# A change to a kernel

A Trainium2 kernel in raw Bass. Each change is traced through the code before it is run; then its result is given, and at the end why.

## The inputs

From the reference program:

~~~python
kernel_name = 'mk_recurrent_d2_jaxref_r8_f5b4fe'
~~~

The reference program's inputs, by name, type and shape:

~~~text
L0_attn_hidden_states: float32 [8, 256, 256]
L0_attn_Wq: float32 [3072, 256]
L0_attn_Wk: float32 [3072, 256]
L0_attn_Wv: float32 [2048, 256]
L0_attn_Wo: float32 [256, 2048]
L0_ffn_wq_gate: int32 [704, 256]
L0_ffn_s_gate: float32 [704]
L0_ffn_wq_up: int32 [704, 256]
L0_ffn_s_up: float32 [704]
L0_ffn_wq_down: int32 [256, 704]
L0_ffn_s_down: float32 [256]
L1_attn_w_qkv: float32 [768, 256]
L1_attn_q_norm_w: float32 [16]
L1_attn_k_norm_w: float32 [16]
L1_attn_w_proj: float32 [256, 256]
L1_attn_b_proj: float32 [256]
L1_ffn_router_w: float32 [8, 256]
L1_ffn_gate_w: float32 [8, 256, 176]
L1_ffn_up_w: float32 [8, 256, 176]
L1_ffn_down_w: float32 [8, 176, 256]
L1_ffn_s_gate_w: float32 [256, 352]
L1_ffn_s_gate_b: float32 [352]
L1_ffn_s_up_w: float32 [256, 352]
L1_ffn_s_up_b: float32 [352]
L1_ffn_s_down_w: float32 [352, 256]
L1_ffn_s_down_b: float32 [256]
~~~

## The kernel

This version passes the check below. Parts that the changes do not touch are left out, as marked.

~~~python
from contextlib import ExitStack
import math
import concourse.bass as bass
from concourse import mybir
F32 = mybir.dt.float32
F32R = mybir.dt.float32r
I32 = mybir.dt.int32
ALU = mybir.AluOpType
ACT = mybir.ActivationFunctionType
AX = mybir.AxisListType
P = 128
D = 256
KC = D // P
NTOK, SEQ, BATCH = 2048, 256, 8
NT = NTOK // P
STEP = 512
NSTEP = NTOK // STEP
TT = STEP // P
# ... lines 19 to 21 left out
HALF = DR // 2
# ... lines 23 to 36 left out
TB = SEQ // P
# ... lines 38 to 40 left out
NCHUNK, CHUNK = 10, 512
# ... lines 42 to 49 left out
class Names:
# ... lines 51 to 54 left out
    def ps(self, name, shape=(P, 512)):
        return self.ctx.enter_context(self.nc.psum_tensor(self.prefix + name, list(shape), F32))
# ... lines 57 to 68 left out
class Shared0:
    def __init__(self, nc, ctx):
        n = Names(nc, ctx, "s0_")
        self.tab = n.sb("tab", [P, 4, SEQ])
        self.xs = n.sb("xs", [P, 2, 2, KC, STEP], F32R)
class Shared1:
    def __init__(self, nc, ctx, sh):
        n = Names(nc, ctx, "s1_")
        self.w = sh.wh[:, 0:6 * D * KC].rearrange("p (q c n) -> p q c n", q=2, c=KC)
        self.pt = sh.wh[:, 6 * D * KC:W_END].rearrange("p (r q n) -> p r q n", r=2, q=2)
# ... lines 79 to 99 left out
def norm_rows(dve, l1, rows):
    for t in range(TB):
        i = dve.tensor_scalar(l1.xt[:, t, :], rows[:, t, :], l1.mv[:, t, 0:1], l1.tmp[:, t:t + 1], ALU.subtract, ALU.mult)
    return i
def stage_first(nc, a, sh, s0, xn_dram, g_dram, wgu_dram, wd_dram, w1_dram, wp_dram):
# ... lines 105 to 107 left out
    NHID, NRAW, NSPLIT = 3, 4, 3
# ... lines 109 to 117 left out
    with ExitStack() as ctx:
# ... lines 119 to 128 left out
        hid = n.sb("hid", [P, NHID, 2, STEP], F32R)
# ... lines 130 to 133 left out
        T = [n.ps(f"turn{i}") for i in range(KC)]
        G = [n.ps(f"gate{i}") for i in range(2)]
        U = [n.ps(f"up{i}") for i in range(2)]
        Y = [n.ps(f"down{i}") for i in range(2)]
        S = {s: n.sem(s) for s in ("id_in", "own", "consts", "ve_ready", "rs_ready", "xn_ready", "turned", "xs_hi", "xs_lo",
                                   "scale_in", "sd_in", "padded", "w_hi", "w_lo", "d_hi", "d_lo", "nqk_raw", "up_full", "act_ready",
                                   "prod", "hid_hi", "hid_lo", "down_done", "y_ready", "y_act", "y_out",
                                   "const_in", "piece_hi", "piece_lo", "rw_hi", "const_done")}
# ... lines 142 to 149 left out
        def piece(i):
# ... lines 151 to 153 left out
            if kind == "g":
                at = slice(m * CHUNK, (m + 1) * CHUNK)
                return from_, sh.wh[:, at], sh.wl[:, at]
            to = split[:, OUT[i] % NSPLIT, :, 0:cols]
            return from_, to[:, 0], to[:, 1]
        with nc.Block() as block:
# ... lines 160 to 230 left out
            def _(pool):
# ... lines 232 to 237 left out
                for K in range(L):
# ... lines 239 to 241 left out
                    for i in PIECE_AT.get(K, []):
                        raw_, hi, lo = piece(i)
                        pool.wait_ge(S["piece_hi"], i + 1)
                        pool.tensor_tensor(lo, raw_, hi, ALU.subtract).then_inc(S["piece_lo"], 1)
# ... lines 246 to 252 left out
            def _(act):
                def weights_hi(k):
                    for i in range(2):
                        if k == 0:
                            act.wait_ge(w_in[i], 16)
                        act.activation(part(i, w[i][:, 0, :], k), part(i, raw[i][:, :], k), ACT.Copy, bias=-128.0).then_inc(S["w_hi"], 1)
                def down_hi(k):
                    if k == 0:
                        act.wait_ge(w_in[2], 32)
                    act.activation(part(2, w[2][:, 0, :], k), part(2, raw[2][:, :], k), ACT.Copy, bias=-128.0).then_inc(S["d_hi"], 1)
                def xs_hi(si):
# ... lines 264 to 267 left out
                    for c in range(KC):
                        act.wait_ge(S["turned"], KC * si + c + 1)
                        act.activation(xs[:, slot, 0, c, :], T[c][:, :], ACT.Copy).then_inc(S["xs_hi"], 1)
# ... lines 271 to 280 left out
                for K in range(L):
# ... lines 282 to 295 left out
                    if K >= NHID:
                        act.wait_ge(S["down_done"], K - NHID + 1)
                    act.activation(hid[:, K % NHID, 0, :], act_g[:, K % 2, :], ACT.Copy).then_inc(S["hid_hi"], 1)
                    for i in PIECE_AT.get(K, []):
# ... lines 300 to 303 left out
                        act.activation(hi, raw_, ACT.Copy).then_inc(S["piece_hi"], 1)
                    if K == 4:
                        act.wait_ge(S["const_in"], 96)
                        act.activation(sh.rw[:, 0, :, :], rr[:, :, :], ACT.Copy).then_inc(S["rw_hi"], 1)
                y_silu(NSTEP - 1)
            @block.vector
            def _(dve):
# ... lines 311 to 327 left out
                def norm_x(si):
# ... lines 329 to 336 left out
                    for t in range(TT):
                        i = dve.tensor_scalar(xn[:, si % 2, t, :], x[:, tiles + t, :], mv[:, t, 0:1], tmp[:, t:t + 1], ALU.subtract, ALU.mult)
                    i.then_inc(S["xn_ready"], 1)
                def xs_lo(si):
                    slot = STEPS[si] % 2
                    for c in range(KC):
                        dve.wait_ge(S["xs_hi"], KC * si + c + 1)
                        dve.tensor_tensor(xs[:, slot, 1, c, :], T[c][:, :], xs[:, slot, 0, c, :], ALU.subtract).then_inc(S["xs_lo"], 1)
                def low_part(i, k):
                    return dve.scalar_tensor_tensor(out=part(i, w[i][:, 1, :], k), in0=part(i, raw[i][:, :], k), scalar=-128.0,
                                                    in1=part(i, w[i][:, 0, :], k), op0=ALU.add, op1=ALU.subtract)
# ... lines 348 to 374 left out
                for K in range(L):
# ... lines 376 to 395 left out
                    dve.tensor_tensor(hid[:, K % NHID, 1, :], act_g[:, K % 2, :], hid[:, K % NHID, 0, :], ALU.subtract)\
                       .then_inc(S["hid_lo"], 1)
                    if K == 5:
                        dve.wait_ge(S["rw_hi"], 1)
                        dve.tensor_tensor(sh.rw[:, 1, :, :], rr[:, :, :], sh.rw[:, 0, :, :], ALU.subtract).then_inc(S["const_done"], 1)
# ... lines 401 to 403 left out
            def _(pe):
                def turn(si):
# ... lines 406 to 427 left out
                def down(K):
# ... lines 429 to 434 left out
                    for tt in range(TT):
                        o = Y[tt // 2][:, (tt % 2) * D:(tt % 2 + 1) * D]
                        hh, hl = (hid[:, K % NHID, q, tt * P:(tt + 1) * P] for q in range(2))
# ... lines 438 to 443 left out
                turn(0)
                for K in range(L):
                    si, k = divmod(K, HT)
                    up(K)
                    if k == 3 and si + 1 < NSTEP:
                        turn(si + 1)
# ... lines 450 to 453 left out
def stage_attention0(nc, a, sh, s0, l1, xn_dram, g_dram, w1_dram, wp_dram, wgu_dram):
    UN = 2 * HG
    N = NST * UN
    NJ = 4
    NRAW = 4
# ... lines 459 to 466 left out
        before = [(FIRST[u], own)] if 0 <= own < NST else []
        after = []
# ... lines 469 to 477 left out
    JOB = {job: i for i, job in enumerate(ORDER)}
# ... lines 479 to 500 left out
    MERGES = {(d, i): 2 * (d - LAST) + i for d in range(LAST, NST) for i in range(2)}
    NEEDS = {"rk0": C_RK, "rq0": C_RQ, "v0": C_V + 1, "q0": C_QK, "k0": C_QK + 1, "q2": C_QK + 2, "k2": C_QK + 3, "o0": C_O + 1}
    with ExitStack() as ctx:
        n_ = Names(nc, ctx, "a0_")
# ... lines 505 to 513 left out
        pr = n_.sb("pr", [P, 2, 2, SEQ])
        pt = n_.sb("pt", [P, 2, 2, 512], F32R)
        ot = n_.sb("ot", [P, 2, HG, STEP], F32R)
        nb, sm, ri = (n_.sb(s, [P, 2, 2]) for s in ("nb", "sm", "ri"))
        PJ = [n_.ps(f"job{i}") for i in range(NJ)]
        PS = [n_.ps(f"score{i}") for i in range(2)]
        PT = n_.ps("turn")
        PO = n_.ps("out")
# ... lines 522 to 524 left out
        S = {s: n_.sem(s) for s in (
            "w_hi", "w_lo", "job_full", "job_free", "job_hi", "rot_add", "rot_hi", "rot_lo", "score_full",
            "max_ready", "exp_ready", "sum_inv", "norm_ready", "turn_full", "turn_hi", "turn_free", "pv_done", "out_hi",
# ... lines 528 to 539 left out
        with nc.Block() as block:
            @block.sync
            def _(sp):
# ... lines 543 to 552 left out
                def stack_k(d, j):
# ... lines 554 to 556 left out
                    for part, copies in ((0, 2), (1, 1)):
                        for r in range(2):
                            for copy in range(copies):
                                at = HALF * (2 * copy + r)
                                sp.dma_start(sk[at:at + HALF, part, j, :].bitcast(F32),
                                             rot["k"][HALF * j:HALF * (j + 1), 2 * (1 - part) + r, :]).then_inc(kstack_in[j], 16)
                def stack_q(d, j):
# ... lines 564 to 566 left out
                    for part in range(2):
                        for r in range(2):
                            at = HALF * (2 * part + r)
                            sp.dma_start(sq[at:at + HALF, j, :].bitcast(F32),
                                         rot["q"][HALF * j:HALF * (j + 1), 2 * (1 - part) + r, :]).then_inc(qstack_in[j], 16)
                def load_rest(d, i):
# ... lines 573 to 577 left out
                    at = extra(d, i, 0) % NRAW
                    sp.dma_start(raw[:, at, :].rearrange("p (t d) -> p t d", t=2),
                                 a["x"][t * P:(t + 2) * P, :].rearrange("(t p) d -> p t d", p=P)).then_inc(raw_in[at], 16)
                    at += 1
                    sp.dma_start(raw[:, at, :], g_dram[d - LAST, :, i]).then_inc(raw_in[at], 16)
# ... lines 583 to 624 left out
            def _(pool):
                def rotate(d, q, i):
                    r = rot[q]
                    pool.wait_ge(S["job_free"], JOB[(f"r{q}1", d)] + 1)
                    pool.tensor_tensor(r[:, 0, :], r[:, 0, :], r[:, 2, :], ALU.subtract).then_inc(S["rot_add"], 1)
                    pool.tensor_tensor(r[:, 1, :], r[:, 1, :], r[:, 3, :], ALU.add).then_inc(S["rot_add"], 1)
                def rotate_lo(d, q, i):
                    r = rot[q]
                    pool.wait_ge(S["rot_hi"], 2 * d + i + 1)
                    pool.tensor_tensor(r[:, 0:2, :].bitcast(F32R), r[:, 0:2, :], r[:, 2:4, :],
                                       ALU.subtract).then_inc(S["rot_lo"], 1)
                def normalise(n):
                    pool.wait_ge(S["sum_inv"], n + 1)
                    e = pr[:, n % 2]
                    pool.tensor_tensor(e, e, ri[:, n % 2, :].unsqueeze(2).broadcast_to([P, 2, SEQ]), ALU.mult)\
                        .then_inc(S["norm_ready"], 1)
                def merge(d, i):
                    acc = sacc[:, (d - LAST) * TT + 2 * i:(d - LAST) * TT + 2 * i + 2, :]
                    k, at = MERGES[d, i], extra(d, i, 0) % NRAW
                    xg = [raw[:, at + j, :].rearrange("p (t d) -> p t d", t=2) for j in range(2)]
                    for j in range(2):
                        pool.wait_ge(raw_in[at + j], 16 * (extra(d, i, j) // NRAW + 1))
# ... lines 647 to 655 left out
                for st, u in SLOTS:
# ... lines 657 to 663 left out
                    if (st, u) in CHUNK_AT:
                        i = CHUNK_AT[st, u]
                        at = slice(CHUNK * (i % NCHUNK), CHUNK * (i % NCHUNK + 1))
                        pool.wait_ge(S["w_hi"], i + 1)
                        pool.tensor_tensor(wl[:, at], raw[:, i % NRAW, :], wh[:, at], ALU.subtract).then_inc(S["w_lo"], 1)
# ... lines 669 to 674 left out
            def _(act):
                def job_hi(job):
                    name, _ = job
                    if name[0] in "qkv":
                        act.wait_ge(S["job_full"], JOB[job] + 1)
                        act.activation(target(job)[0], PJ[JOB[job] % NJ][:, :], ACT.Copy,
                                       scale=SCALE0 if name[0] == "q" else 1.0).then_inc(S["job_hi"], 1)
                def rot_hi(d, q, i):
                    act.wait_ge(S["rot_add"], 4 * d + 2 * i + 2)
                    act.activation(rot[q][:, 2:4, :].bitcast(F32R), rot[q][:, 0:2, :], ACT.Copy).then_inc(S["rot_hi"], 1)
                def exps(n):
                    act.wait_ge(S["max_ready"], n + 1)
                    if n >= 2:
                        act.wait_ge(S["turn_full"], n - 1)
                    for t in range(2):
                        i = act.activation(pr[:, n % 2, t, :], PS[n % 2][:, t * SEQ:(t + 1) * SEQ], ACT.Exp,
                                           bias=nb[:, n % 2, t:t + 1], accum_out=sm[:, n % 2, t:t + 1])
                    i.then_inc(S["exp_ready"], 1)
                def turn_hi(n):
                    act.wait_ge(S["turn_full"], n + 1)
                    if n >= 2:
                        act.wait_ge(S["pv_done"], n - 1)
                    act.activation(pt[:, n % 2, 0, :], PT[:, :], ACT.Copy).then_inc(S["turn_hi"], 1)
                def out_hi(n):
                    act.wait_ge(S["pv_done"], n + 1)
                    act.activation(ot[:, 0, n // 2 % HG, :], PO[:, :], ACT.Copy).then_inc(S["out_hi"], 1)
                for st, u in SLOTS:
# ... lines 702 to 712 left out
                    if 0 <= n < N:
                        turn_hi(n)
                    for job in second:
                        job_hi(job)
                    if (st, u) in CHUNK_AT:
# ... lines 718 to 720 left out
                        act.activation(wh[:, CHUNK * (i % NCHUNK):CHUNK * (i % NCHUNK + 1)], raw[:, i % NRAW, :], ACT.Copy)\
                           .then_inc(S["w_hi"], 1)
            @block.vector
            def _(dve):
                dve.memset(sk[DR:P, 1, :, :].bitcast(F32), 0.0).then_inc(S["zeroed"], 1)
                def job_out(job):
                    name, d = job
                    bank, i = PJ[JOB[job] % NJ], int(name[-1])
                    if name[0] == "r":
# ... lines 730 to 735 left out
                        for s in range(2):
                            m = dve.tensor_tensor(rot[q][:, 2 * half + s, :].rearrange("p (b n) -> p b n", b=2),
                                                  bank[:, :].rearrange("p (b n) -> p b n", b=2),
                                                  tab[:, 2 * "qk".index(q) + (s if half == 0 else 1 - s), :].unsqueeze(1)
                                                  .broadcast_to([P, 2, SEQ]), ALU.mult)
                        m.then_inc(S["job_free"], 1)
                    elif name[0] == "o":
                        dve.wait_ge(S["job_full"], JOB[job] + 1)
                        at = (d % NSTEP) * TT + 2 * i
                        acc = sacc[:, at:at + 2, :]
# ... lines 746 to 751 left out
                    else:
                        hi, lo = target(job)
                        dve.wait_ge(S["job_hi"], SPLIT[job] + 1)
                        if name[0] == "q":
                            dve.scalar_tensor_tensor(out=lo, in0=bank[:, :], scalar=SCALE0, in1=hi, op0=ALU.mult, op1=ALU.subtract)\
                               .then_inc(S["job_free"], 1)
                        else:
                            dve.tensor_tensor(lo, bank[:, :], hi, ALU.subtract).then_inc(S["job_free"], 1)
# ... lines 760 to 773 left out
                def rotate(d, q, i):
                    r = rot[q]
                    dve.wait_ge(S["job_free"], JOB[(f"r{q}1", d)] + 1)
                    dve.tensor_tensor(r[:, 0, :], r[:, 0, :], r[:, 2, :], ALU.subtract).then_inc(S["rot_add"], 1)
                    dve.tensor_tensor(r[:, 1, :], r[:, 1, :], r[:, 3, :], ALU.add).then_inc(S["rot_add"], 1)
                def rotate_lo(d, q, i):
                    r = rot[q]
                    dve.wait_ge(S["rot_hi"], 2 * d + i + 1)
                    dve.tensor_tensor(r[:, 0:2, :].bitcast(F32R), r[:, 0:2, :], r[:, 2:4, :],
                                       ALU.subtract).then_inc(S["rot_lo"], 1)
                for st, u in SLOTS:
# ... lines 785 to 794 left out
                    if 0 <= n - 2 < N and n % 2 == 1:
                        h = (n - 2) // 2
                        dve.wait_ge(S["out_hi"], h + 1)
                        dve.tensor_tensor(ot[:, 1, h % HG, :], PO[:, :], ot[:, 0, h % HG, :], ALU.subtract).then_inc(S["out_free"], 1)
# ... lines 799 to 803 left out
                    if 0 <= n < N:
                        dve.wait_ge(S["turn_hi"], n + 1)
                        dve.tensor_tensor(pt[:, n % 2, 1, :], PT[:, :], pt[:, n % 2, 0, :], ALU.subtract).then_inc(S["turn_free"], 1)
# ... lines 807 to 813 left out
            def _(pe):
                def do_job(job):
                    name, d = job
                    at = JOB[job]
                    if at >= NJ:
                        pe.wait_ge(S["job_free"], at - NJ + 1)
                    if name in NEEDS and d % NSTEP == 0 and d >= NSTEP:
                        pe.wait_ge(S["w_lo"], chunk_count(d // NSTEP, NEEDS[name]))
                    bank = PJ[at % NJ]
# ... lines 823 to 845 left out
                def scores(n):
# ... lines 847 to 855 left out
                    for t in range(2):
                        out = PS[n % 2][:, t * SEQ:(t + 1) * SEQ]
                        a, z = bb * SEQ + t * P, bb * SEQ
                        product(pe, out, (qn[:, h % 2, 0, a:a + P], qn[:, h % 2, 1, a:a + P]),
                                (kn[:, h % 2, 0, z:z + SEQ], kn[:, h % 2, 1, z:z + SEQ]), True, False)
                        pe.matmul(out, sq[:, h, a:a + P], sk[:, 0, h, z:z + SEQ], start=False, stop=False)
                        i = pe.matmul(out, sq[:, h, a:a + P], sk[:, 1, h, z:z + SEQ], start=False, stop=True)
                    i.then_inc(S["score_full"], 1)
                def turn(n):
                    pe.wait_ge(S["norm_ready"], n + 1)
                    if n >= 1:
                        pe.wait_ge(S["turn_free"], n)
                    for kc in range(2):
                        for t in range(2):
                            i = pe.transpose(PT[:, kc * SEQ + t * P:kc * SEQ + (t + 1) * P], pr[:, n % 2, t, kc * P:(kc + 1) * P],
                                             ident[:, :])
                    i.then_inc(S["turn_full"], 1)
                def values(n):
                    d, h, bb = n // UN, n % UN // 2, n % 2
                    pe.wait_ge(S["turn_free"], n + 1)
                    if bb == 0:
                        if n >= 2:
                            pe.wait_ge(S["out_free"], n // 2)
                        pe.wait_ge(S["job_free"], JOB["v3", d] + 1)
                    for kc in range(2):
                        vv = [v[:, d % 2, s, 2 * bb + kc, h * DV:(h + 1) * DV] for s in range(2)]
                        pp = [pt[:, n % 2, s, kc * SEQ:(kc + 1) * SEQ] for s in range(2)]
                        i = product(pe, PO[:, bb * SEQ:(bb + 1) * SEQ], vv, pp, kc == 0, kc == 1)
                    i.then_inc(S["pv_done"], 1)
                for st, u in SLOTS:
                    n = UN * st + u
                    first, second = slot_jobs(st, u)
                    if 0 <= n + 1 < N:
                        scores(n + 1)
                    for job in first:
                        do_job(job)
                    if 0 <= n < N:
                        turn(n)
                    for job in second:
                        do_job(job)
                    if 0 <= n - 1 < N:
                        values(n - 1)
def stage_layer1(nc, sh, l1, wgu_dram, wd_dram, ct_dram, out):
    N = BATCH * H1
    L = MT * NSTEP
    NJ, NPS, NSTK, NGU, ND, NCB, NHID = 3, 1, 3, 3, 3, 3, 3
    SLOTS = range(-H1, N + 5)
    T, Q, V, S_, P_, LOG, CMB, GU, DH = 4, 12, 12, 4, 12, 20, 4, 12, 6
    COST = {"T": T, "Q0": Q, "Q1": Q, "V": V, "P0": P_, "P1": P_, "L": LOG, "C": CMB, "G": GU, "U": GU, "D0": DH, "D1": DH}
    UNIT, SLOT_GOAL, EARLY_GOAL = 10, 30.6, 14
    def attn_jobs(n):
        b, u = divmod(n, H1)
        jobs = []
        if b + 1 < BATCH and u in (0, 1, 5):
            jobs.append((("Q0", "Q1", None, None, None, "V")[u], b + 1))
        if u == 3 and b + 2 < BATCH:
            jobs.append(("T", b + 2))
        if u in (3, 4) and b >= 1:
            jobs.append((f"P{u - 3}", b - 1))
        m, r = divmod(n + 4, H1)
        if r % 2 == 0 and 0 <= m < BATCH:
            jobs.append((f"S{r // 2}", m))
        s, r = divmod(n + 12, 2 * H1)
        if r in (0, 5) and 0 <= s < NSTEP:
            jobs.append(("L" if r == 0 else "C", s))
        return jobs
    def cost(job):
        return COST[job[0]] if job[0] in COST else S_
    PIECES = [x for K in range(L + 2) for x in (("G", K), ("D0", K - 2), ("U", K), ("D1", K - 2)) if x[1] >= 0 and not (K >= L and x[1] == K)]
    ITEMS, left, credit = {}, list(PIECES), 0.0
    for n in SLOTS:
        ITEMS[n] = attn_jobs(n)
        if n >= -12:
            credit += (SLOT_GOAL - UNIT if n >= 0 else EARLY_GOAL) - sum(cost(j) for j in ITEMS[n])
            while left and (credit >= cost(left[0]) / 2 or n == SLOTS[-1]):
                credit -= cost(left[0])
                ITEMS[n] = ITEMS[n] + [left.pop(0)]
    AT = {item: n for n in SLOTS for item in ITEMS[n]}
    ORDER = [("T", 0)] + [item for n in SLOTS for item in ITEMS[n] if item[0][0] != "D"]
    JOB = {item: i for i, item in enumerate(ORDER)}
    U_AT = {n: [K for K in range(L) if AT["U", K] == n] for n in SLOTS}
    HID_AT = {n: [K for K in range(L) if AT["U", K] + 1 == n] for n in SLOTS}
    SUM_AT = {AT["D1", MT * (s + 1) - 1] + 1: s for s in range(NSTEP)}
# ... lines 939 to 947 left out
        s, k = step_of(K)
        return s * ME + max(k - NSH, 0)
    def shared_before(K):
        s, k = step_of(K)
        return s * NSH + min(k, NSH)
    def experts(t):
        first, last = t * P // I1, (t * P + P - 1) // I1
        return [(e, max(e * I1 - t * P, 0), min((e + 1) * I1 - t * P, P)) for e in range(first, last + 1)]
    CB_COUNT, at = [], [0] * NCB
    for j in range(ME * NSTEP):
        at[j % NCB] += 16 * len(experts(j % ME))
        CB_COUNT.append(at[j % NCB])
    with ExitStack() as ctx:
        n_ = Names(nc, ctx, "l1_")
        x1, ident, w, wp, pt, wgu, xt = sh.x1, sh.ident, l1.w, l1.wp, l1.pt, l1.wgu, l1.xt
        s1 = n_.sb("s1", [P, 2, TT, D])
        xs = n_.sb("xs", [P, 2, 2, KC, STEP], F32R)
        qk, sqr = n_.sb("qk", [P, TB, 2 * D]), n_.sb("sqr", [P, TB, 2 * D])
        ss, rq, tq, three_halves = (n_.sb(s, [P, 4 * H1]) for s in ("ss", "rq", "tq", "three_halves"))
        stq, stk = n_.sb("stq", [P, TB, H1, 4, D1]), n_.sb("stk", [P, TB, H1, 4, D1])
        zq, sk = n_.sb("zq", [P, NSTK, 2, SEQ], F32R), n_.sb("sk", [P, NSTK, SEQ], F32R)
        vc = n_.sb("vc", [P, 2, TB, H1, D1], F32R)
        vp = n_.sb("vp", [P, TB, VG, VBLK], F32R)
        pr = n_.sb("pr", [P, 3, 2, SEQ])
        ot = n_.sb("ot", [P, 2, VG, SEQ], F32R)
        nb, sm, ri = (n_.sb(s, [P, 3, 2]) for s in ("nb", "sm", "ri"))
        gt, ga = n_.sb("gt", [P, 2, STEP]), n_.sb("ga", [P, 2, STEP])
        gz = n_.sb("gz", [P, STEP])
        hid = n_.sb("hid", [P, NHID, 2, STEP], F32R)
        wd = n_.sb("wd", [P, ND, 2, D], F32R)
        cb = n_.sb("cb", [P, NCB, STEP])
        lg, eq, oh, oh2 = (n_.sb(s, [P, TT, E]) for s in ("lg", "eq", "oh", "oh2"))
        m1 = n_.sb("m1", [P, TT])
        ct = n_.sb("ct", [E, STEP])
        y, yt = n_.sb("y", [P, 2, 2 * D]), n_.sb("yt", [P, 2, 2 * D])
        PJ = [n_.ps(f"job{i}") for i in range(NJ)]
        PS = [n_.ps(f"score{i}") for i in range(NPS)]
        PT = n_.ps("turn")
        PO = n_.ps("out")
        Y = [n_.ps(f"down{i}") for i in range(2)]
        job_free = [n_.sem(f"job_free{i}") for i in range(NJ)]
        gu_in = l1.gu_in
        d_in, cb_in = ([n_.sem(f"{s}_in{i}") for i in range(3)] for s in ("d", "cb"))
        ct_stored = [n_.sem(f"ct_stored{i}") for i in range(2)]
        S = {s: n_.sem(s) for s in (
            "own", "consts", "zeroed", "vp_zeroed", "job_full", "xs_hi", "v_hi", "spread",
            "sq_ready", "ms_ready", "newton", "scaled", "weighted", "k_hi", "q_hi", "k_lo", "q_lo",
            "score_full", "max_ready", "exp_ready", "sum_inv", "norm_ready", "turn_full", "turn_hi", "turn_free",
            "pv_done", "out_hi", "out_free", "tanh_ready", "gate_done", "cmul", "hid_hi", "hid_lo", "down_done",
            "lg_exp", "cm_ready", "y_ready", "y_tanh", "y_act", "gated", "merged", "stored")}
        def wait_free(engine, item):
            i = JOB[item]
            engine.wait_ge(job_free[i % NJ], i // NJ + 1)
        def wait_full(engine, item):
            engine.wait_ge(S["job_full"], JOB[item] + 1)
        def bank_of(item):
            return PJ[JOB[item] % NJ] if item in JOB else None
        def free_of(item):
            return job_free[JOB[item] % NJ]
        def tokens(m, t):
            at = (m % 2) * SEQ + t * P
            return slice(at, at + P)
        def heads(t, part, half):
            at = part * D + half * P
            return qk[:, t, at:at + P].rearrange("p (h d) -> p h d", d=D1).unsqueeze(2).broadcast_to([P, 8, 2, D1])
        def half_of(rows, t, half):
            return rows[:, t, 8 * half:8 * half + 8]
        def wait_merged(engine, s):
            engine.wait_ge(S["merged"], 2 * s + 2)
        with nc.Block() as block:
            @block.sync
            def _(sp):
                def load_gu(K):
                    if K >= NGU:
                        sp.wait_ge(S["job_full"], JOB["U", K - NGU] + 1)
                    sp.dma_start(wgu[:, K % NGU].bitcast(F32), wgu_dram[K % MT]).then_inc(gu_in[K % NGU], 16)
                def load_d(K):
                    if K >= ND:
                        sp.wait_ge(S["down_done"], 2 * (K - ND) + 2)
                    sp.dma_start(wd[:, K % ND].bitcast(F32), wd_dram[K % MT]).then_inc(d_in[K % ND], 16)
# ... lines 1028 to 1033 left out
                def load_cb(K):
                    s, k = step_of(K)
                    j = routed_before(K)
                    if j >= NCB:
                        sp.wait_ge(S["cmul"], j - NCB + 1)
                    for e, lo, hi in experts(k - NSH):
                        sp.dma_start(cb[lo:hi, j % NCB, :], ct_dram[s % 2, e:e + 1, :].broadcast_to([hi - lo, STEP]))\
                          .then_inc(cb_in[j % NCB], 16)
# ... lines 1042 to 1061 left out
            def _(pool):
# ... lines 1063 to 1065 left out
                def root_rms(m, i):
# ... lines 1067 to 1073 left out
                    pool.tensor_tensor(tq[:, :], three_halves[:, :], tq[:, :], ALU.subtract).then_inc(S["newton"], 1)
# ... lines 1075 to 1082 left out
                def q_lo(m, half, t):
                    pool.wait_ge(S["q_hi"], 4 * m + 2 * half + t + 1)
                    pool.tensor_tensor(half_of(stq, t, half)[:, :, 1::2, :].bitcast(F32R), heads(t, 0, half),
                                       half_of(stq, t, half)[:, :, 0::2, :], ALU.subtract).then_inc(S["q_lo"], 1)
# ... lines 1087 to 1098 left out
                def normalise(n):
                    pool.wait_ge(S["sum_inv"], n + 1)
                    e = pr[:, n % 3]
                    pool.tensor_tensor(e, e, ri[:, n % 3, :].unsqueeze(2).broadcast_to([P, 2, SEQ]), ALU.mult)\
                        .then_inc(S["norm_ready"], 1)
                def combine(K):
                    j = routed_before(K)
                    wait_free(pool, ("U", K))
                    pool.wait_ge(cb_in[j % NCB], CB_COUNT[j])
                    pool.tensor_tensor(ga[:, K % 2, :], ga[:, K % 2, :], cb[:, j % NCB, :], ALU.mult).then_inc(S["cmul"], 1)
                def hid_lo(K):
                    pool.wait_ge(S["hid_hi"], K + 1)
                    pool.tensor_tensor(hid[:, K % NHID, 1, :], ga[:, K % 2, :], hid[:, K % NHID, 0, :], ALU.subtract).then_inc(S["hid_lo"], 1)
# ... lines 1112 to 1116 left out
                def merge(s, i):
                    at = slice(s * TT + 2 * i, s * TT + 2 * i + 2)
                    yy = y[:, i, :].rearrange("p (t d) -> p t d", t=2)
                    pool.wait_ge(S["gated"], 2 * s + i + 1)
                    pool.tensor_tensor(x1[:, at, :], x1[:, at, :], yy, ALU.add).then_inc(S["merged"], 1)
# ... lines 1122 to 1153 left out
            def _(act):
                def job_out(item):
                    name, m = item
                    bank = bank_of(item)
                    if name == "T":
                        wait_full(act, item)
                        act.activation(xs[:, m // 2 % 2, 0, :, (m % 2) * SEQ:(m % 2 + 1) * SEQ],
                                       bank[:, :].rearrange("p (c n) -> p c n", c=KC), ACT.Copy).then_inc(S["xs_hi"], 1)
                    elif name == "V":
# ... lines 1163 to 1165 left out
                        act.activation(vc[:, 0].rearrange("p t h d -> p (t h d)"), bank[:, :], ACT.Copy).then_inc(S["v_hi"], 1)
# ... lines 1167 to 1171 left out
                    elif name[0] == "S":
                        pair = m * (H1 // 2) + int(name[1])
                        r = pair % NSTK
                        wait_full(act, item)
                        if pair >= NSTK:
                            act.wait_ge(S["score_full"], 2 * (pair - NSTK) + 2)
                        for h in range(2):
                            act.activation(zq[64 * h:64 * h + 64, r, h, :], bank[64 * h:64 * h + 64, 0:SEQ], ACT.Copy)
                        act.activation(sk[:, r, :], bank[:, SEQ:2 * SEQ], ACT.Copy).then_inc(free_of(item), 1)
                    elif name == "C":
                        wait_full(act, item)
                        if m >= 1:
                            act.wait_ge(ct_stored[(m - 1) % 2], 16 * ((m - 1) // 2 + 1))
                        act.activation(ct[:, :], bank[0:E, :], ACT.Copy, scale=0.5).then_inc(free_of(item), 1)
                    elif name == "G":
                        wait_full(act, item)
                        if m >= 2:
                            if is_shared(m - 2):
                                act.wait_ge(S["gate_done"], shared_before(m - 2) + 1)
                            else:
                                wait_free(act, ("G", m - 2))
                        if is_shared(m):
                            k = m % MT
                            if shared_before(m) >= 1:
                                act.wait_ge(S["gate_done"], shared_before(m))
                            act.activation(gz[:, :], bank[:, :], ACT.Identity, bias=sh.half_bias[:, k:k + 1], scale=0.5)
                            act.activation(gt[:, m % 2, :], bank[:, :], ACT.Tanh, bias=sh.half_bias[:, k:k + 1], scale=0.5)\
                               .then_inc(free_of(item), 1)
                        else:
                            act.activation(gt[:, m % 2, :], bank[:, :], ACT.Tanh, scale=0.5).then_inc(S["tanh_ready"], 1)
                def k_hi(m, half):
                    act.wait_ge(S["scaled"], m + 1)
                    if m >= 1:
                        wait_full(act, (f"S{4 * half + 3}", m - 1))
                    for t in range(TB):
                        act.activation(half_of(stk, t, half)[:, :, 0:2, :].bitcast(F32R), heads(t, 1, half), ACT.Copy)\
                           .then_inc(S["k_hi"], 1)
                def q_hi(m, half):
                    act.wait_ge(S["weighted"], m + 1)
                    if m >= 1:
                        wait_full(act, (f"S{4 * half + 3}", m - 1))
                    for t in range(TB):
                        act.activation(half_of(stq, t, half)[:, :, 0::2, :].bitcast(F32R), heads(t, 0, half), ACT.Copy)\
                           .then_inc(S["q_hi"], 1)
# ... lines 1216 to 1231 stand in the diff
                        wait_full(act, ("P1", g // VG - 1))
                    act.activation(ot[:, 0, g % VG, :], PO[:, 0:SEQ], ACT.Copy).then_inc(S["out_hi"], 1)
                def hid_hi(K):
                    if is_shared(K):
                        wait_free(act, ("U", K))
                    else:
                        act.wait_ge(S["cmul"], routed_before(K) + 1)
                    if K >= NHID:
                        act.wait_ge(S["down_done"], 2 * (K - NHID) + 2)
                    act.activation(hid[:, K % NHID, 0, :], ga[:, K % 2, :], ACT.Copy).then_inc(S["hid_hi"], 1)
                def y_tanh(s):
                    for i in range(2):
                        act.wait_ge(S["y_ready"], 2 * s + i + 1)
                        act.activation(yt[:, i, :], y[:, i, :], ACT.Tanh, scale=0.5).then_inc(S["y_tanh"], 1)
                job_out(("T", 0))
                for n in SLOTS:
                    b, u = divmod(n, H1)
                    s, r = divmod(n + 12, 2 * H1)
                    first, second = halves(n)
                    if 0 <= n - 2 < N:
                        turn_hi(n - 2)
                    if b + 1 < BATCH:
                        if u in (8, 11):
                            k_hi(b + 1, (u - 8) // 3)
                        if u in (9, 12):
                            q_hi(b + 1, (u - 9) // 3)
                    if r == 1 and 0 <= s < NSTEP:
                        wait_free(act, ("L", s))
                        act.activation(lg[:, :, :], lg[:, :, :], ACT.Exp).then_inc(S["lg_exp"], 1)
                    if n >= 6 and (n - 6) % 4 == 0 and (n - 6) // 4 < VG * BATCH:
                        out_hi((n - 6) // 4)
                    if 0 <= n + 1 < N:
                        exps(n + 1)
                    for item in first:
# ... lines 1266 to 1273 left out
            def _(dve):
# ... lines 1275 to 1287 left out
                def job_out(item):
                    name, m = item
                    bank = bank_of(item)
                    if name == "T":
                        at = slice((m % 2) * SEQ, (m % 2 + 1) * SEQ)
                        dve.wait_ge(S["xs_hi"], m + 1)
                        dve.tensor_tensor(xs[:, m // 2 % 2, 1, :, at], bank[:, :].rearrange("p (c n) -> p c n", c=KC),
                                          xs[:, m // 2 % 2, 0, :, at], ALU.subtract).then_inc(free_of(item), 1)
                    elif name == "V":
                        dve.wait_ge(S["v_hi"], m + 1)
                        dve.tensor_tensor(vc[:, 1].rearrange("p t h d -> p (t h d)"), bank[:, :],
                                          vc[:, 0].rearrange("p t h d -> p (t h d)"), ALU.subtract).then_inc(free_of(item), 1)
# ... lines 1300 to 1314 left out
                    elif name == "L":
# ... lines 1316 to 1318 left out
                        dve.tensor_tensor(lg[:, :, :], logits, rows(m1[:, :]), ALU.subtract).then_inc(free_of(item), 1)
# ... lines 1320 to 1354 left out
                def k_lo(m, half):
                    for t in range(TB):
                        dve.wait_ge(S["k_hi"], 4 * m + 2 * half + t + 1)
                        dve.tensor_tensor(half_of(stk, t, half)[:, :, 2:4, :].bitcast(F32R), heads(t, 1, half),
                                          half_of(stk, t, half)[:, :, 0:2, :], ALU.subtract).then_inc(S["k_lo"], 1)
# ... lines 1360 to 1375 left out
                        own(dve.tensor_tensor(eq[:, :, :], eq[:, :, :], ranks, ALU.mult))
                        own(dve.tensor_reduce(m1[:, :], eq[:, :, :], AX.X, ALU.max))
                        own(dve.tensor_tensor(oh2[:, :, :], eq[:, :, :], rows(m1[:, :]), ALU.is_equal))
                        own(dve.tensor_tensor(oh2[:, :, :], oh2[:, :, :], oh[:, :, :], ALU.add))
                    else:
                        own(dve.tensor_tensor(oh2[:, :, :], oh2[:, :, :], lg[:, :, :], ALU.mult))
                        own(dve.tensor_reduce(m1[:, :], oh2[:, :, :], AX.X, ALU.add))
                        own(dve.reciprocal(m1[:, :], m1[:, :]))
                        if s >= 1:
                            wait_full(dve, ("C", s - 1))
                        dve.tensor_tensor(oh[:, :, :], oh2[:, :, :], rows(m1[:, :]), ALU.mult).then_inc(S["cm_ready"], 1)
                def out_lo(g):
                    dve.wait_ge(S["out_hi"], g + 1)
                    dve.tensor_tensor(ot[:, 1, g % VG, :], PO[:, 0:SEQ], ot[:, 0, g % VG, :], ALU.subtract).then_inc(S["out_free"], 1)
                def y_sum(s):
                    for i in range(2):
                        dve.wait_ge(S["down_done"], 2 * (MT * (s + 1) - 1) + i + 1)
                        if s >= 1:
                            dve.wait_ge(S["merged"], 2 * (s - 1) + i + 1)
                        dve.tensor_tensor(y[:, i, :].rearrange("p (t d) -> p t d", t=2), Y[i][:, :].rearrange("p (t d) -> p t d", t=2),
                                          sh.db[:, :].unsqueeze(1).broadcast_to([P, 2, D]), ALU.add).then_inc(S["y_ready"], 1)
                def y_act(s):
                    for i in range(2):
                        dve.wait_ge(S["y_tanh"], 2 * s + i + 1)
                        dve.scalar_tensor_tensor(out=y[:, i, :], in0=yt[:, i, :], scalar=1.0, in1=y[:, i, :],
                                                 op0=ALU.add, op1=ALU.mult).then_inc(S["y_act"], 1)
                job_out(("T", 0))
                norm_x(1)
                dve.memset(zq[64:P, :, 0, :].bitcast(F32), 0.0).then_inc(S["zeroed"], 1)
                dve.memset(zq[0:64, :, 1, :].bitcast(F32), 0.0).then_inc(S["zeroed"], 1)
                for n in SLOTS:
                    b, u = divmod(n, H1)
                    first, second = halves(n)
                    if 0 <= n + 1 < N:
                        dve.wait_ge(S["score_full"], n + 2)
# ... lines 1411 to 1418 stand in the diff
                        y_act(SUM_AT[n - 1])
                    if n >= 6 and (n - 6) % 4 == 0 and (n - 6) // 4 < VG * BATCH:
                        out_lo((n - 6) // 4)
                    if 0 <= b + 1 and b + 3 < BATCH and u == 14:
                        stats_x(b + 3)
                    if 0 <= b and b + 2 < BATCH and u == 0:
                        norm_x(b + 2)
                    if b + 1 < BATCH:
                        if u == 2:
                            sum_squares(b + 1)
                        if u == 6:
                            scale_rows(b + 1)
                        if u in (8, 12):
                            k_lo(b + 1, (u - 8) // 4)
                    s, r = divmod(n + 12, 2 * H1)
                    if r in (1, 2, 3) and 0 <= s < NSTEP:
                        routing(s, r - 1)
                    for item in first:
                        job_out(item)
                    if 0 <= n + 1 < N:
                        dve.wait_ge(S["exp_ready"], n + 2)
                        dve.reciprocal(ri[:, (n + 1) % 3, :], sm[:, (n + 1) % 3, :]).then_inc(S["sum_inv"], 1)
                    for item in second:
                        job_out(item)
                if SLOTS[-1] in SUM_AT:
                    y_act(SUM_AT[SLOTS[-1]])
            @block.tensor
            def _(pe):
                def do_item(item):
                    name, m = item
                    if name[0] == "D":
                        half = int(name[1])
                        s, k = step_of(m)
                        pe.wait_ge(S["hid_lo"], m + 1)
                        pe.wait_ge(d_in[m % ND], 16 * (m // ND + 1))
                        if k == 0 and s >= 1:
                            pe.wait_ge(S["y_ready"], 2 * (s - 1) + half + 1)
                        wh, wl = (wd[:, m % ND, q, :] for q in range(2))
                        for tt in (2 * half, 2 * half + 1):
                            o = Y[half][:, (tt % 2) * D:(tt % 2 + 1) * D]
                            hh, hl = (hid[:, m % NHID, q, tt * P:(tt + 1) * P] for q in range(2))
# ... lines 1460 to 1464 left out
                    at = JOB[item]
                    if at >= NJ:
                        pe.wait_ge(job_free[at % NJ], at // NJ)
                    bank = PJ[at % NJ]
                    if name == "T":
                        pe.wait_ge(l1.xn_ready, m + 1)
                        for c in range(KC):
                            for t in range(TB):
                                i = pe.transpose(bank[:, c * SEQ + t * P:c * SEQ + (t + 1) * P], xt[:, t, c * P:(c + 1) * P], ident[:, :])
# ... lines 1474 to 1484 left out
                    elif name[0] == "S":
# ... lines 1486 to 1488 left out
                        for k, rows in enumerate((stq, stk)):
                            for t in range(TB):
                                i = pe.transpose(bank[:, k * SEQ + t * P:k * SEQ + (t + 1) * P],
# ... lines 1492 to 1500 left out
                            wait_free(pe, ("T", 2 * m + j))
                        for t in range(TT):
                            for c in range(KC):
                                i = product(pe, bank[:, t * E:(t + 1) * E], [xs[:, m % 2, q, c, t * P:(t + 1) * P] for q in range(2)],
                                            [sh.rw[:, q, c, :] for q in range(2)], c == 0, c == KC - 1)
                    elif name == "C":
                        pe.wait_ge(S["cm_ready"], m + 1)
                        for t in range(TT):
                            i = pe.transpose(bank[0:E, t * P:(t + 1) * P], oh[:, t, :], ident[:, :])
                    else:
                        s, k = step_of(m)
                        g = "GU".index(name)
                        if k == 0 and g == 0:
                            for j in range(2):
                                wait_free(pe, ("T", 2 * s + j))
                        if g == 0:
                            pe.wait_ge(gu_in[m % NGU], 16 * (m // NGU + 1))
                        for c in range(KC):
                            a = g * 2 * P + c * P
                            i = product(pe, bank[:, :], [wgu[:, m % NGU, q, a:a + P] for q in range(2)],
                                        [xs[:, s % 2, q, c, :] for q in range(2)], c == 0, c == KC - 1)
                    i.then_inc(S["job_full"], 1)
                def scores(n):
                    m, u = divmod(n, H1)
                    r = n // 2 % NSTK
                    if n >= NPS:
                        pe.wait_ge(S["exp_ready"], n - NPS + 1)
                    if n == 0:
                        pe.wait_ge(S["zeroed"], 2)
                    if u % 2 == 0:
                        wait_free(pe, (f"S{u // 2}", m))
                    for t in range(2):
                        i = pe.matmul(PS[n % NPS][:, t * SEQ:(t + 1) * SEQ], zq[:, r, u % 2, t * P:(t + 1) * P], sk[:, r, :],
                                      start=True, stop=True)
# ... lines 1535 to 1556 stand in the diff
                    i.then_inc(S["pv_done"], 1)
                do_item(("T", 0))
                pe.wait_ge(l1.w_in, 64)
                for n in SLOTS:
                    first, second = halves(n)
                    if 0 <= n + 1 < N:
                        scores(n + 1)
                    for item in first:
                        do_item(item)
                    for item in second:
                        do_item(item)
                    if 0 <= n - 1 < N:
                        turn(n - 1)
                    if 0 <= n - 2 < N:
                        values(n - 2)
def program(nc, a, out):
    xn0 = nc.dram_tensor("xn0_scratch", [NSTEP, P, 2, KC, STEP], F32, kind="Internal").ap()
    g0 = nc.dram_tensor("g0_scratch", [NSTEP, P, 2, 2 * D], F32, kind="Internal").ap()
    w1 = nc.dram_tensor("w1_scratch", [KC, P, 2, 3 * D], F32, kind="Internal").ap()
    wp = nc.dram_tensor("wp_scratch", [2, P, 2, 2 * D], F32, kind="Internal").ap()
    wgu = nc.dram_tensor("wgu_scratch", [MT, P, 2, 2 * D], F32, kind="Internal").ap()
    wd = nc.dram_tensor("wd_scratch", [MT, P, 2, D], F32, kind="Internal").ap()
    ct = nc.dram_tensor("ct_scratch", [2, E, STEP], F32, kind="Internal").ap()
    with ExitStack() as ctx:
        sh = Shared(nc, ctx)
        l1 = Shared1(nc, ctx, sh)
        with ExitStack() as ctx0:
            s0 = Shared0(nc, ctx0)
            stage_first(nc, a, sh, s0, xn0, g0, wgu, wd, w1, wp)
            stage_attention0(nc, a, sh, s0, l1, xn0, g0, w1, wp, wgu)
        stage_layer1(nc, sh, l1, wgu, wd, ct, out)
def tile_weights(gate, up, down):
    import numpy as np
    order = list(range(ME, MT)) + list(range(ME))
# ... lines 1591 to 1599 left out
def rope_tables():
    import numpy as np
    freq = (np.float32(1.0) / np.float32(10000.0) ** (np.arange(0, DR, 2, dtype=np.float32) / np.float32(DR))).astype(np.float32)
    angle = (np.arange(SEQ, dtype=np.float32)[None, :] * freq[:, None]).astype(np.float32)
# ... lines 1604 to 1626 left out
def kernel(**inputs):
# ... lines 1628 to 1662 left out
    return r.results[0]["out_x"].reshape(BATCH, SEQ, D)
~~~

## The check

Each version is built for the chip and then run in the instruction-level simulator with its race detector on. The run must end, and the outputs must be finite and agree with the reference within bounds. A version can fail by a data race, a semaphore race, a deadlock, NaN or inf, wrong values, a read of memory that it has not written, or a refusal by the build. The simulator fills memory that was never written with NaN and refuses most reads of bytes that still belong to an earlier tile.

## Change 1, to the kernel above

~~~diff
--- before.py
+++ after.py
@@ -1216,16 +1216,18 @@
                 def exps(n):
                     act.wait_ge(S["max_ready"], n + 1)
                     if n >= 3:
-                        act.wait_ge(S["turn_full"], n - 2)
+                        act.wait_ge(S["turn_full"], 2 * (n - 2))
                     for t in range(2):
                         i = act.activation(pr[:, n % 3, t, :], PS[n % NPS][:, t * SEQ:(t + 1) * SEQ], ACT.Exp,
                                            bias=nb[:, n % 3, t:t + 1], accum_out=sm[:, n % 3, t:t + 1])
                     i.then_inc(S["exp_ready"], 1)
                 def turn_hi(n):
-                    act.wait_ge(S["turn_full"], n + 1)
                     if n >= 2:
                         act.wait_ge(S["pv_done"], n - 1)
-                    act.activation(pt[:, n % 2, 0, :], PT[:, :], ACT.Copy).then_inc(S["turn_hi"], 1)
+                    for kc in range(2):
+                        at = slice(kc * SEQ, (kc + 1) * SEQ)
+                        act.wait_ge(S["turn_full"], 2 * n + kc + 1)
+                        act.activation(pt[:, n % 2, 0, at], PT[:, at], ACT.Copy).then_inc(S["turn_hi"], 1)
                 def out_hi(g):
                     act.wait_ge(S["pv_done"], 4 * g + 4)
                     if g >= VG:
@@ -1411,8 +1413,10 @@
                         dve.tensor_reduce(nb[:, (n + 1) % 3, :], PS[(n + 1) % NPS][:, :].rearrange("p (t k) -> p t k", t=2), AX.X,
                                           ALU.max, negate=True).then_inc(S["max_ready"], 1)
                     if 0 <= n - 2 < N:
-                        dve.wait_ge(S["turn_hi"], n - 1)
-                        dve.tensor_tensor(pt[:, n % 2, 1, :], PT[:, :], pt[:, n % 2, 0, :], ALU.subtract).then_inc(S["turn_free"], 1)
+                        for kc in range(2):
+                            at = slice(kc * SEQ, (kc + 1) * SEQ)
+                            dve.wait_ge(S["turn_hi"], 2 * (n - 2) + kc + 1)
+                            dve.tensor_tensor(pt[:, n % 2, 1, at], PT[:, at], pt[:, n % 2, 0, at], ALU.subtract).then_inc(S["turn_free"], 1)
                     if n in SUM_AT:
                         y_sum(SUM_AT[n])
                     if n - 1 in SUM_AT:
@@ -1535,22 +1539,22 @@
                     i.then_inc(S["score_full"], 1)
                 def turn(n):
                     pe.wait_ge(S["norm_ready"], n + 1)
-                    if n >= 1:
-                        pe.wait_ge(S["turn_free"], n)
                     for kc in range(2):
+                        if n >= 1:
+                            pe.wait_ge(S["turn_free"], 2 * (n - 1) + kc + 1)
                         for t in range(2):
                             i = pe.transpose(PT[:, kc * SEQ + t * P:kc * SEQ + (t + 1) * P], pr[:, n % 3, t, kc * P:(kc + 1) * P],
                                              ident[:, :])
-                    i.then_inc(S["turn_full"], 1)
+                        i.then_inc(S["turn_full"], 1)
                 def values(n):
                     m, u = divmod(n, H1)
                     a, e = divmod(u, 4)
-                    pe.wait_ge(S["turn_free"], n + 1)
                     if e == 0:
                         pe.wait_ge(S["spread"], VG * m + a + 1)
                         if n >= 4:
                             pe.wait_ge(S["out_free"], n // 4)
                     for kc in range(2):
+                        pe.wait_ge(S["turn_free"], 2 * n + kc + 1)
                         for q in range(2):
                             i = pe.matmul(PO[:, 0:SEQ], vp[:, kc, a, e * P:(e + 1) * P], pt[:, n % 2, q, kc * SEQ:(kc + 1) * SEQ],
                                           start=(e == 0 and kc == 0 and q == 0), stop=(e == 3 and kc == 1 and q == 1))
~~~

### Trace

1. Hunks in order.
 - `exps`: the wait on `turn_full` becomes `2 * (n - 2)`. It guards the reuse of slot `pr[:, n % 3]`.
 - `turn_hi`: one ACT copy of `PT[:, :]` becomes two copies of 256 columns. Each has its own `turn_full` wait and `turn_hi` increment.
 - DVE loop: one subtract becomes two of 256 columns, waiting `turn_hi` at `2 * (n - 2) + kc + 1`, with two `turn_free` increments.
 - PE `turn`: the `turn_free` wait moves inside `kc`, and `turn_full` is incremented per `kc`.
 - PE `values`: the `turn_free` wait moves inside `kc`.
 - Memory touched: PSUM tensor `PT` (`n_.ps("turn")`), SBUF `pt` and `pr`. No new tensor, so no space sum is needed.

2. `exps`. Does the new threshold still cover the slot's last reader? `exps(n)` overwrites slot n % 3, last read by `turn(n - 3)`. After `turn(m)` the count is 2m + 2, so for m = n - 3 it is 2(n - 2). n = 3 needs `turn(0)` complete, count 2, and the wait is 2. n = 127 (N = 8 * 16, reading H1 as 16 from `half_of` and `heads`) needs 250, and 2 * 125 = 250. The threshold is exact.

3. `turn_hi(n)`, hand run.
 - n = 0: waits `turn_full` 1, copies columns 0:256, `turn_hi` becomes 1; waits 2, copies 256:512, `turn_hi` becomes 2.
 - n = 5: waits 11 and 12; `turn(5)` brings the count from 10 to 11 and 12.
 - n = 127: waits 255 and 256, the final total.
 - `pv_done >= n - 1` now stands before the `turn_full` waits. It means `values(n - 2)` has finished reading `pt[:, n % 2]`, and it still precedes both writes. In slot order `values(n - 2)` does not depend on `turn_hi(n)`, so the moved wait makes no cycle.

4. DVE. At loop index 2 the turn number is 0: waits 1 and 2, reads `PT[:, 0:256]` then `PT[:, 256:512]`, and writes `pt[:, 0, 1, at]`; `turn_free` goes to 1 and 2. At loop index 7 (turn 5): waits 11 and 12. Parity n % 2 equals (n - 2) % 2, so the slot matches ACT's. One input is in PSUM and one in SBUF, with 4-byte output, which is legal. The overwritten low half was last read by `values(n - 4)` in loop numbering. ACT waited for that before its copy, and `turn_hi` carries the order on to DVE. The bytes are ordered.

5. turn(0) takes no `turn_free` wait. Each value means that DVE has finished half kc of the previous turn, and DVE ran after ACT's read of that half. By bytes, no half of `PT` is overwritten early.

6. PE `values`. values(0) waits 1 before kc 0 and 2 before kc 1; values(5) waits 11 and 12. `pt[:, n % 2, q, kc * SEQ:(kc + 1) * SEQ]` is exactly the half that DVE and ACT finished. The `e == 0` wait on `out_free` still stands before the first start matmul into `PO`. The accumulation group stays open across the new wait; no other printed TensorE instruction addresses `PO`, so nothing clears its written bits in between.

7. Deadlock. In slot n PE runs `turn(n - 1)`, which needs DVE's work on turn n - 2. DVE does that in its loop index n after ACT's `turn_hi(n - 2)`, which needs `turn(n - 2)` from PE's slot n - 1. Each threshold equals a count reached by earlier work. Left-out lines could hold another wait on these semaphores; none is printed, and the counts close.

8. Semaphore races. `turn_full` is incremented by PE only, `turn_hi` by ACT only, `turn_free` by DVE only. Transposes complete in program order, so the increment on the second transpose of a half covers the first. Nothing here mixes increments.

9. PSUM bank use. How large is `PT`? `ps` has the default shape (P, 512) in F32: 512 * 4 = 2048 bytes per partition, precisely one bank on all four quadrants. Both halves, columns 0:256 and 256:512, therefore lie in the same bank. The Trainium skill's PSUM page states that two engines on the same bank and quadrant at the same time collide, at disjoint columns too, and reads against reads included; it asks for semaphore guards by bank, not by address. Does anything order the engines by bank now?

10. First trip, turn(0). PE does the two transposes of kc 0, and the second sets `turn_full` to 1. For kc 1 there is no wait, because `if n >= 1` is false. PE goes straight on to write `PT[:, 256:384]` and `PT[:, 384:512]`. ACT in its `turn_hi(0)` waits only `turn_full >= 1` and then reads `PT[:, 0:256]`, partitions 0 to 127. No edge runs from PE's kc 1 transposes to ACT's kc 0 read, nor back. In the old text ACT waited for the single increment after all four transposes, so the bank was idle of PE.

11. Does a later trip order this pair by another route? For turn(6), kc 1 waits `turn_free` 12, which is DVE's finish of turn 5. It says nothing of ACT's read of turn 6. ACT's wait is `turn_full >= 13`, given before kc 1 is written. The pair remains unordered for every n. That ACT often arrives later because of its other jobs is timing, not order.

12. Second pair: ACT against DVE. After ACT's first copy, `turn_hi` is 2n + 1 and DVE may read `PT[:, 0:256]`. ACT's next instruction reads `PT[:, 256:512]` after only `turn_full >= 2n + 2`, typically already met. No wait on `turn_free` stands between. Two engines read one bank on all quadrants concurrently, and this is the intended overlap, so it is likely at nearly every n.

13. Third pair: DVE against PE. After DVE's first half `turn_free` is 2n + 1, and `turn(n + 1)` kc 0 may write `PT[:, 0:256]` while DVE reads `PT[:, 256:512]`. Nothing orders these either.

14. Do other printed stages overlap in one bank? `stage_first` splits its turn by `c`, but there `T` has one bank per `c`, so ACT's `T[c]` read does not meet PE's other write. `Y[half]` is likewise a bank per half. Splitting by half inside one bank is new with this change.

15. Weighing. Byte order, counts, slots and progress all close. Three pairs of accesses to the bank of `PT` have lost their order: PE write against ACT read, ACT read against DVE read, DVE read against PE write. The overlap of step 12 is built in and would be met at the first turns. The remaining doubt is whether the detector judges PSUM by bank or only by bytes; by bytes the version would be clean. The forecast is a data race as a PSUM bank conflict on `PT`.

Verdict before the run: it fails with a data race (chance of passing: 22 in 100).

### Result

The version failed with a data race.

~~~text
PsumBankConflict: PSUM bank conflict (core 0): Activation READ(l1_turn) and the earlier PE WRITE(l1_turn) both use PSUM bank 4, partitions 0-31, and nothing orders them: the earlier instruction is PE instruction #5650 and engine Activation is only synchronized with PE instructions through #5648.
Prior Instruction I-18072 :  PE Matmult out=[dt.float32@l1_turn_set+384:[[512, 128], [1, 128]]] in=[dt.float32@s_ident_set:[[128, 128], [1, 128]], dt.float32@l1_pr_set+384:[[1536, 128], [1, 128]]] start_tensor_calc=True stop_tensor_calc=True is_transpose=True tile_size=(128, 128) tile_position=(0, 0)  update:S[l1_turn_full]++1
Current Instruction I-13758 : ACT Activation wait:S[l1_turn_full]>=1 out=[dt.float32r@s_wh_set+3072:[[5120, 128], [1, 256]]] in=[dt.float32@l1_turn_set:[[512, 128], [1, 256]], 0, 1, 0] func=ActivationFunctionType.Copy  update:S[l1_turn_hi]++1
~~~

## Why change 1 failed

Another version passed the same check. Against the failing version:

~~~diff
--- before.py
+++ after.py
@@ -898,7 +898,7 @@
 def stage_layer1(nc, sh, l1, wgu_dram, wd_dram, ct_dram, out):
     N = BATCH * H1
     L = MT * NSTEP
-    NJ, NPS, NSTK, NGU, ND, NCB, NHID = 3, 1, 3, 3, 3, 3, 3
+    NJ, NPS, NSTK, NGU, ND, NCB, NHID = 2, 1, 3, 3, 3, 3, 3
     SLOTS = range(-H1, N + 5)
     T, Q, V, S_, P_, LOG, CMB, GU, DH = 4, 12, 12, 4, 12, 20, 4, 12, 6
     COST = {"T": T, "Q0": Q, "Q1": Q, "V": V, "P0": P_, "P1": P_, "L": LOG, "C": CMB, "G": GU, "U": GU, "D0": DH, "D1": DH}
@@ -982,7 +982,7 @@
         y, yt = n_.sb("y", [P, 2, 2 * D]), n_.sb("yt", [P, 2, 2 * D])
         PJ = [n_.ps(f"job{i}") for i in range(NJ)]
         PS = [n_.ps(f"score{i}") for i in range(NPS)]
-        PT = n_.ps("turn")
+        PT = [n_.ps(f"turn{i}") for i in range(2)]
         PO = n_.ps("out")
         Y = [n_.ps(f"down{i}") for i in range(2)]
         job_free = [n_.sem(f"job_free{i}") for i in range(NJ)]
@@ -1216,18 +1216,16 @@
                 def exps(n):
                     act.wait_ge(S["max_ready"], n + 1)
                     if n >= 3:
-                        act.wait_ge(S["turn_full"], 2 * (n - 2))
+                        act.wait_ge(S["turn_full"], n - 2)
                     for t in range(2):
                         i = act.activation(pr[:, n % 3, t, :], PS[n % NPS][:, t * SEQ:(t + 1) * SEQ], ACT.Exp,
                                            bias=nb[:, n % 3, t:t + 1], accum_out=sm[:, n % 3, t:t + 1])
                     i.then_inc(S["exp_ready"], 1)
                 def turn_hi(n):
+                    act.wait_ge(S["turn_full"], n + 1)
                     if n >= 2:
                         act.wait_ge(S["pv_done"], n - 1)
-                    for kc in range(2):
-                        at = slice(kc * SEQ, (kc + 1) * SEQ)
-                        act.wait_ge(S["turn_full"], 2 * n + kc + 1)
-                        act.activation(pt[:, n % 2, 0, at], PT[:, at], ACT.Copy).then_inc(S["turn_hi"], 1)
+                    act.activation(pt[:, n % 2, 0, :], PT[n % 2][:, :], ACT.Copy).then_inc(S["turn_hi"], 1)
                 def out_hi(g):
                     act.wait_ge(S["pv_done"], 4 * g + 4)
                     if g >= VG:
@@ -1413,10 +1411,8 @@
                         dve.tensor_reduce(nb[:, (n + 1) % 3, :], PS[(n + 1) % NPS][:, :].rearrange("p (t k) -> p t k", t=2), AX.X,
                                           ALU.max, negate=True).then_inc(S["max_ready"], 1)
                     if 0 <= n - 2 < N:
-                        for kc in range(2):
-                            at = slice(kc * SEQ, (kc + 1) * SEQ)
-                            dve.wait_ge(S["turn_hi"], 2 * (n - 2) + kc + 1)
-                            dve.tensor_tensor(pt[:, n % 2, 1, at], PT[:, at], pt[:, n % 2, 0, at], ALU.subtract).then_inc(S["turn_free"], 1)
+                        dve.wait_ge(S["turn_hi"], n - 1)
+                        dve.tensor_tensor(pt[:, n % 2, 1, :], PT[n % 2][:, :], pt[:, n % 2, 0, :], ALU.subtract).then_inc(S["turn_free"], 1)
                     if n in SUM_AT:
                         y_sum(SUM_AT[n])
                     if n - 1 in SUM_AT:
@@ -1539,22 +1535,22 @@
                     i.then_inc(S["score_full"], 1)
                 def turn(n):
                     pe.wait_ge(S["norm_ready"], n + 1)
+                    if n >= 2:
+                        pe.wait_ge(S["turn_free"], n - 1)
                     for kc in range(2):
-                        if n >= 1:
-                            pe.wait_ge(S["turn_free"], 2 * (n - 1) + kc + 1)
                         for t in range(2):
-                            i = pe.transpose(PT[:, kc * SEQ + t * P:kc * SEQ + (t + 1) * P], pr[:, n % 3, t, kc * P:(kc + 1) * P],
+                            i = pe.transpose(PT[n % 2][:, kc * SEQ + t * P:kc * SEQ + (t + 1) * P], pr[:, n % 3, t, kc * P:(kc + 1) * P],
                                              ident[:, :])
-                        i.then_inc(S["turn_full"], 1)
+                    i.then_inc(S["turn_full"], 1)
                 def values(n):
                     m, u = divmod(n, H1)
                     a, e = divmod(u, 4)
+                    pe.wait_ge(S["turn_free"], n + 1)
                     if e == 0:
                         pe.wait_ge(S["spread"], VG * m + a + 1)
                         if n >= 4:
                             pe.wait_ge(S["out_free"], n // 4)
                     for kc in range(2):
-                        pe.wait_ge(S["turn_free"], 2 * n + kc + 1)
                         for q in range(2):
                             i = pe.matmul(PO[:, 0:SEQ], vp[:, kc, a, e * P:(e + 1) * P], pt[:, n % 2, q, kc * SEQ:(kc + 1) * SEQ],
                                           start=(e == 0 and kc == 0 and q == 0), stop=(e == 3 and kc == 1 and q == 1))
~~~

The whole of layer 1's `PT` is one PSUM bank: `shape=(P, 512)` in F32 is 2048 bytes per partition. The change moved `i.then_inc(S["turn_full"], 1)` inside `kc`, so the count reaches 1 after two of the four transposes of `turn(0)`. ACT's `act.wait_ge(S["turn_full"], 2 * n + kc + 1)` is then met, and it reads `PT[:, 0:256]`. PE meanwhile writes columns 256 to 511, with no wait because `if n >= 1` is false.

The message fits: PE #5650 writes at `l1_turn_set+384`, the fourth transpose. ACT waits `>=1` and is synchronized only through #5648, likely the second transpose. The columns are disjoint, but the bank is not.

The message and the PSUM page give the rule: different engines on one bank and quadrant must be ordered, whatever the columns. The original kernel had it through one increment after all four transposes and the wait `n + 1`.

The repair restores the single increment and whole-bank `turn_hi` and `turn_free` handoffs, which cures the fault. `PT[n % 2]` lets the next turn use another bank; `turn_free >= n - 1` guards its reuse. `NJ` falls from 3 to 2 so that 2 + 1 + 2 + 1 + 2 stays at 8 banks.

A run on the chip would be expected to go wrong whenever the accesses overlap: the PSUM page reports an error and wrong reads. Not run.

The trace in hindsight. The forecast was right. Steps 9 and 10 decided it: one 2048-byte bank, and ACT released after two transposes of `turn(0)`. The result settles step 15's doubt: the detector judges by bank, since it objected to disjoint columns. It reports the pair of step 10; the pairs of steps 12 and 13 follow from the printed waits but were not reported. The passing version orders the pair of step 12 again through whole-turn counts, and `PT[n % 2]` puts the two turns of step 13's pair in different banks. Step 7 noted that left-out lines could hold another wait. Step 12's "likely at nearly every n" is a timing guess that no run shows.

To carry over. When one PSUM handoff between engines is split into finer semaphore steps, check that the pieces lie in different banks or quadrants; disjoint columns of one bank do not make the overlap safe.
